# Routed-expert slot pipeline: weights picked into SBUF by the Vector engine, transposed up-projection, routing weight applied at evacuation

A Trainium2 kernel in raw Bass, reviewed for correctness before it was run.

## The reference

~~~python
import numpy as np
import jax
import jax.numpy as jnp
def _softmax(x, axis=-1):
    return jax.nn.softmax(x, axis=axis)
def _gelu(x):
    return jax.nn.gelu(x, approximate=True)
def _silu(x):
    return jax.nn.silu(x)
def _sigmoid(x):
    return jax.nn.sigmoid(x)
def _layernorm(x, axis=-1, eps=1e-05):
    m = jnp.mean(x, axis=axis, keepdims=True)
    v = jnp.var(x, axis=axis, keepdims=True)
    return (x - m) / jnp.sqrt(v + eps)
def _scatter_add(tgt, idx, src, axis=0):
    return tgt.at[idx].add(src)
def _segment_sum(src, seg, n):
    return jax.ops.segment_sum(src, seg, n)
kernel_name = 'mk_xattn_ffn_d1_seqx_r8_cd3f0d'
def setup_inputs(seed: int=0):
    np.random.seed(seed)
    _w = jnp.asarray
    def _rec_inputs():
        import jax
        import jax.numpy as jnp
        _rk = jax.random.key(seed)
        x = -0.000125 + 0.9999 * jax.random.normal(jax.random.fold_in(_rk, 1), (4, 256, 256), jnp.float32)
        _lenS = 256 - jax.random.randint(jax.random.fold_in(_rk, 7), (4,), 0, max(1, 256 // 4) + 1, jnp.int32)
        _lenS2 = 256 - jax.random.randint(jax.random.fold_in(_rk, 8), (4,), 0, max(1, 256 // 4) + 1, jnp.int32)
        itok_BxS_13_99985 = jax.random.randint(jax.random.fold_in(_rk, 11), (4, 256), 13, 99986, jnp.int32)
        _ctx_2048P = jax.random.normal(jax.random.fold_in(_rk, 12), (4, 16, 256), jnp.float32)
        _ctx_2048c = jax.random.dirichlet(jax.random.fold_in(_rk, 512), 0.3 * jnp.ones((16,), jnp.float32), (4, 256))
        _ctx_2048t = jnp.einsum('bsk,bkd->bsd', _ctx_2048c, _ctx_2048P)
        _ctx_2048t = _ctx_2048t * jax.lax.rsqrt(jnp.mean(jnp.square(_ctx_2048t)) + 1e-12) * 0.953939
        ctx_2048 = 6.82029e-06 + 0.0200006 * (_ctx_2048t + 0.3 * jax.random.normal(jax.random.fold_in(_rk, 612), (4, 256, 256), jnp.float32))
        return (x, itok_BxS_13_99985, ctx_2048)
    x, itok_BxS_13_99985, ctx_2048 = _rec_inputs()
    def _L0_xattn_setup():
        import jax, jax.numpy as jnp
        import numpy as np
        B, S, D = (4, 512, 256)
        E = 4
        F = 1024 // E
        VOCAB = 12500
        key = jax.random.key(seed)
        k1, k2, k3, k4, k5 = jax.random.split(key, 5)
        hidden_states = jax.random.normal(k1, (B, S, D), dtype=jnp.float32)
        token_ids = jax.random.randint(k2, (B, S), 0, VOCAB, dtype=jnp.int64)
        Wg = jax.random.normal(k3, (E, F, D), dtype=jnp.float32) * 0.02
        Wu = jax.random.normal(k4, (E, F, D), dtype=jnp.float32) * 0.02
        Wd = jax.random.normal(k5, (E, D, F), dtype=jnp.float32) * 0.02
        return {'hidden_states': hidden_states, 'token_ids': token_ids, 'Wg': Wg, 'Wu': Wu, 'Wd': Wd}
    _L0_xattn_all = _L0_xattn_setup()
    _L0_xattn_in = {k: v for k, v in _L0_xattn_all.items() if k in ()}
    del _L0_xattn_all
    def _L0_ffn_setup():
        import jax, jax.numpy as jnp
        import numpy as np
        HIDDEN = 256
        MOE_INTER = 128
        SHARED_INTER = 512
        N_EXPERTS = 16
        TOP_K = 2
        N_GROUP = 4
        TOPK_GROUP = 2
        NORM_TOPK_PROB = True
        ROUTED_SCALING = 1.0
        def relu2(x):
            r = jax.nn.relu(x)
            return r * r
        def _get_topk_indices(scores, e_bias):
            T, E = scores.shape
            s = scores + e_bias[None, :]
            gsz = E // N_GROUP
            group_scores = jax.lax.top_k(s.reshape(T, N_GROUP, gsz), 2)[0].sum(-1)
            group_idx = jax.lax.top_k(group_scores, TOPK_GROUP)[1]
            group_mask = jnp.zeros((T, N_GROUP), dtype=bool).at[jnp.arange(T)[:, None], group_idx].set(True)
            score_mask = jnp.repeat(group_mask, gsz, axis=1)
            masked = jnp.where(score_mask, s, 0.0)
            topk_indices = jax.lax.top_k(masked, TOP_K)[1]
            return jax.lax.stop_gradient(topk_indices)
        def _router(x_flat, router_weight, e_bias):
            logits = jnp.einsum('th,eh->te', x_flat.astype(jnp.float32), router_weight.astype(jnp.float32))
            scores = jax.nn.sigmoid(logits)
            topk_indices = _get_topk_indices(scores, e_bias)
            topk_weights = jnp.take_along_axis(scores, topk_indices, axis=1)
            if NORM_TOPK_PROB:
                topk_weights = topk_weights / (topk_weights.sum(-1, keepdims=True) + 1e-20)
            return (topk_indices, topk_weights * ROUTED_SCALING)
        key = jax.random.key(seed)
        ks = jax.random.split(key, 6)
        s = 0.02
        hidden_states = jax.random.normal(ks[0], (1, 256, HIDDEN), dtype=jnp.float32)
        router_weight = jax.random.normal(ks[1], (N_EXPERTS, HIDDEN), dtype=jnp.float32) * s
        e_bias = jnp.zeros((N_EXPERTS,), dtype=jnp.float32)
        w_up = jax.random.normal(ks[2], (N_EXPERTS, HIDDEN, MOE_INTER), dtype=jnp.float32) * s
        w_down = jax.random.normal(ks[3], (N_EXPERTS, MOE_INTER, HIDDEN), dtype=jnp.float32) * s
        shared_up = jax.random.normal(ks[4], (HIDDEN, SHARED_INTER), dtype=jnp.float32) * s
        shared_down = jax.random.normal(ks[5], (SHARED_INTER, HIDDEN), dtype=jnp.float32) * s
        return {'hidden_states': hidden_states, 'router_weight': router_weight, 'e_bias': e_bias, 'w_up': w_up, 'w_down': w_down, 'shared_up': shared_up, 'shared_down': shared_down}
    _L0_ffn_all = _L0_ffn_setup()
    _L0_ffn_in = {k: v for k, v in _L0_ffn_all.items() if k in ('router_weight', 'e_bias', 'w_up', 'w_down', 'shared_up', 'shared_down')}
    del _L0_ffn_all
    return {'x': x, 'itok_BxS_13_99985': itok_BxS_13_99985, 'ctx_2048': ctx_2048, 'L0_ffn_router_weight': _L0_ffn_in['router_weight'], 'L0_ffn_e_bias': _L0_ffn_in['e_bias'], 'L0_ffn_w_up': _L0_ffn_in['w_up'], 'L0_ffn_w_down': _L0_ffn_in['w_down'], 'L0_ffn_shared_up': _L0_ffn_in['shared_up'], 'L0_ffn_shared_down': _L0_ffn_in['shared_down']}
def reference(x, itok_BxS_13_99985, ctx_2048, L0_ffn_router_weight, L0_ffn_e_bias, L0_ffn_w_up, L0_ffn_w_down, L0_ffn_shared_up, L0_ffn_shared_down):
    import jax
    import jax.numpy as jnp
    def _L0_xattn_ref(hidden_states, token_ids, Wg, Wu, Wd):
        import jax, jax.numpy as jnp
        import numpy as np
        B, S, D = (4, 512, 256)
        E = 4
        F = 1024 // E
        VOCAB = 12500
        tokens_per_expert = VOCAB // E
        tid = jnp.clip(token_ids, 0, VOCAB - 1)
        expert_ids = jnp.minimum(tid // tokens_per_expert, E - 1)
        out = jnp.zeros_like(hidden_states)
        for e in range(E):
            g = jax.nn.silu(jnp.einsum('bsd,fd->bsf', hidden_states, Wg[e]))
            u = jnp.einsum('bsd,fd->bsf', hidden_states, Wu[e])
            y = jnp.einsum('bsf,df->bsd', g * u, Wd[e])
            out = jnp.where((expert_ids == e)[..., None], y, out)
        return out
    def _L0_ffn_ref(hidden_states, router_weight, e_bias, w_up, w_down, shared_up, shared_down):
        import jax, jax.numpy as jnp
        import numpy as np
        HIDDEN = 256
        MOE_INTER = 128
        SHARED_INTER = 512
        N_EXPERTS = 16
        TOP_K = 2
        N_GROUP = 4
        TOPK_GROUP = 2
        NORM_TOPK_PROB = True
        ROUTED_SCALING = 1.0
        def relu2(x):
            r = jax.nn.relu(x)
            return r * r
        def _get_topk_indices(scores, e_bias):
            T, E = scores.shape
            s = scores + e_bias[None, :]
            gsz = E // N_GROUP
            group_scores = jax.lax.top_k(s.reshape(T, N_GROUP, gsz), 2)[0].sum(-1)
            group_idx = jax.lax.top_k(group_scores, TOPK_GROUP)[1]
            group_mask = jnp.zeros((T, N_GROUP), dtype=bool).at[jnp.arange(T)[:, None], group_idx].set(True)
            score_mask = jnp.repeat(group_mask, gsz, axis=1)
            masked = jnp.where(score_mask, s, 0.0)
            topk_indices = jax.lax.top_k(masked, TOP_K)[1]
            return jax.lax.stop_gradient(topk_indices)
        def _router(x_flat, router_weight, e_bias):
            logits = jnp.einsum('th,eh->te', x_flat.astype(jnp.float32), router_weight.astype(jnp.float32))
            scores = jax.nn.sigmoid(logits)
            topk_indices = _get_topk_indices(scores, e_bias)
            topk_weights = jnp.take_along_axis(scores, topk_indices, axis=1)
            if NORM_TOPK_PROB:
                topk_weights = topk_weights / (topk_weights.sum(-1, keepdims=True) + 1e-20)
            return (topk_indices, topk_weights * ROUTED_SCALING)
        orig_shape = hidden_states.shape
        x = hidden_states.reshape(-1, HIDDEN)
        T = x.shape[0]
        topk_indices, topk_weights = _router(x, router_weight, e_bias)
        combine = jnp.zeros((T, N_EXPERTS), dtype=topk_weights.dtype).at[jnp.arange(T)[:, None], topk_indices].add(topk_weights)
        h1 = jnp.einsum('th,ehi->tei', x, w_up)
        a = relu2(h1) * combine[:, :, None]
        routed = jnp.einsum('tei,eih->th', a, w_down)
        shared = relu2(hidden_states @ shared_up) @ shared_down
        return routed.reshape(orig_shape) + shared
    x = x + _L0_xattn_ref(_layernorm(x, axis=-1), itok_BxS_13_99985, ctx_2048, ctx_2048, ctx_2048)
    x = x + _L0_ffn_ref(_layernorm(x, axis=-1), L0_ffn_router_weight, L0_ffn_e_bias, L0_ffn_w_up, L0_ffn_w_down, L0_ffn_shared_up, L0_ffn_shared_down)
    return x
_drawn_inputs = setup_inputs
def setup_inputs(seed=0):
    import zlib
    import numpy as np
    out = dict(_drawn_inputs(seed))
    spreads = {'L0_ffn_e_bias': (0.0, 0.334)}
    factors = {'L0_ffn_router_weight': 4.355, 'L0_ffn_w_up': 3.074, 'L0_ffn_w_down': 2.814}
    for name, (base, spread) in spreads.items():
        noise = np.random.default_rng([zlib.crc32(name.encode()), seed]).standard_normal(out[name].shape)
        drawn = base * np.exp(spread * noise) if base else spread * noise
        out[name] = jnp.asarray(drawn.astype(out[name].dtype))
    for name, factor in factors.items():
        out[name] = (out[name] * factor).astype(out[name].dtype)
    return out
~~~

## The kernel before

This version passed the check below.

Parts that the change does not touch are left out, as marked.

~~~python
import concourse.bass as bass
from concourse import mybir
from contextlib import ExitStack
F32, F32R, BF16, I32 = mybir.dt.float32, mybir.dt.float32r, mybir.dt.bfloat16, mybir.dt.int32
ALU, ACT = mybir.AluOpType, mybir.ActivationFunctionType
AXX = mybir.AxisListType.X
P = 128
TOKENS, D = 1024, 256
KB = D // P
NT = TOKENS // P
CHUNKS, CT = 2, 4
CW = CT * P
E1, F1, VOCAB = 4, 256, 12500
PER_EXPERT = VOCAB // E1
E2, F2, K2 = 16, 128, 2
GROUPS, GE = 4, 4
SH = 512
SB = SH // P
EPS = 1e-5
ROW = D + 2
SLOT_TILES = (K2 * TOKENS - E2) // P + E2
OUT_OF_BOUNDS = 4096
CONSTS = 15
NXS = 4
STEPS = CHUNKS * E1
NBLK = 2 * STEPS
NG = 8
FIRST = 7
MAIN = 5
AFTER = FIRST + MAIN * NXS
def build(nc, x, token_ids, ctx_w, router_w, e_bias, w_up, w_down, shared_up, shared_down, out):
    ctx = ExitStack()
    with ctx:
        def sb(name, shape, dt=F32):
            return ctx.enter_context(nc.sbuf_tensor(name, shape, dt))
        def sem(name):
            return ctx.enter_context(nc.semaphore(name))
        slots = nc.dram_tensor("slots", [SLOT_TILES * P, ROW], F32, kind="Internal").ap()
        routed = nc.dram_tensor("routed", [K2 * TOKENS, D], F32, kind="Internal").ap()
        X = sb("X", [P, NT, D])
# ... lines 41 to 44 left out
        XTlo = sb("XTlo", [P, KB, TOKENS], F32R)
        ctx_raw = sb("ctx_raw", [P, E1 * KB, D])
        WThi = sb("WThi", [P, E1, KB, F1], F32R)
        WTlo = sb("WTlo", [P, E1, KB, F1], F32R)
        rw_raw = sb("rw_raw", [P, D])
        RWhi = sb("RWhi", [P, KB, P], F32R)
        RWlo = sb("RWlo", [P, KB, P], F32R)
        bias = sb("bias", [P, E2])
        su_raw = sb("su_raw", [P, KB, SH])
        SUhi = sb("SUhi", [P, KB, SH], F32R)
        SUlo = sb("SUlo", [P, KB, SH], F32R)
        sd_raw = sb("sd_raw", [P, SB, D])
        SDhi = sb("SDhi", [P, SB, D], F32R)
        SDlo = sb("SDlo", [P, SB, D], F32R)
        WU = sb("WU", [P, E2 * KB * F2])
        WD = sb("WD", [P, E2 * D])
        ids = sb("ids", [P, TOKENS], I32)
        code = sb("code", [P, TOKENS], BF16)
        sg = sb("sg", [P, 4, CW])
        sq = sb("sq", [P, 4, CW])
        act1 = sb("act1", [P, 4, CW])
        Ghi = sb("Ghi", [P, NG, CW], F32R)
        Glo = sb("Glo", [P, NG, CW], F32R)
        yTs = sb("yTs", [P, KB, CW])
        logits_T = yTs[0:E2, 0, :]
        stats = sb("stats", [P, NT, 6])
        mv = sb("mv", [P, NT, 2])
        rstd = sb("rstd", [P, NT])
        shift = sb("shift", [P, NT])
        var = sb("var", [P, NT])
        minus_half_var = sb("minus_half_var", [P, NT])
        guess = sb("guess", [P, NT], I32)
        XS = sb("XS", [P, NXS, ROW])
        meta = sb("meta", [P, SLOT_TILES * 2], I32)
        XST = sb("XST", [P, 2, D])
        R = sb("R", [P, 2, F2])
        A = sb("A", [P, 2, F2])
        AT = sb("AT", [P, 2, P])
        Y = ctx_raw[:, 0:NXS, :]
        dest = sb("dest", [P, NXS], I32)
        ident = sb("ident", [P, P])
        before = sb("before", [P, P], BF16)
        ones = sb("ones", [P, P], BF16)
        lower_group = sb("lower_group", [P, GROUPS, GROUPS])
        expert_no = sb("expert_no", [P, E2])
        starts = sb("starts", [P, NT])
        tile_no = sb("tile_no", [1, 32])
        pad_row = sb("pad_row", [P, ROW])
        ones_f = sb("ones_f", [P, E2])
        SC = sb("SC", [P, NT, E2])
        biased = sb("biased", [P, NT, E2])
        def over_ids(at, words):
            return ids[:, at:at + words].bitcast(F32)
        pairs = over_ids(0, 192).rearrange("p (n s) -> p n s", s=6)
        gscore = sb("gscore", [P, NT, GROUPS])
        beats = over_ids(192, 128).rearrange("p (t g o) -> p t g o", g=GROUPS, o=GROUPS)
        ties = over_ids(320, 128).rearrange("p (t g o) -> p t g o", g=GROUPS, o=GROUPS)
        grank = sb("grank", [P, NT, GROUPS])
        masked = sb("masked", [P, NT, E2])
        top = sb("top", [P, NT, 8])
        top_i = sb("top_i", [P, NT, 8], mybir.dt.uint32)
        cand = over_ids(448, 256).rearrange("p (k t e) -> p k t e", k=K2, t=NT)
        hit = sb("hit", [P, K2, NT, E2])
# ... lines 108 to 116 left out
        spot_i = sb("spot_i", [P, K2, NT], I32)
        past = yTs[0:1, 0, :].rearrange("p (n e) -> p n e", e=E2)
        texp = sb("texp", [1, 32])
        texp_i = sb("texp_i", [1, 32], I32)
        misc = [ctx.enter_context(nc.psum_tensor(f"misc{i}", [P, CW], F32)) for i in range(2)]
        H = [ctx.enter_context(nc.psum_tensor(f"H{i}", [P, CW], F32)) for i in range(4)]
        YT = [ctx.enter_context(nc.psum_tensor(f"YT{i}", [P, CW], F32)) for i in range(2)]
        W_BANKS = [H[2], H[3], YT[0], YT[1]]
        x_in = [sem(f"x_in{c}") for c in range(CHUNKS)]
        ids_in, ctx_in, rw_in, bias_in = sem("ids_in"), [sem(f"ctx_in{h}") for h in range(2)], sem("rw_in"), sem("bias_in")
        su_in, sd_in, wu_in, wd_in = sem("su_in"), sem("sd_in"), sem("wu_in"), sem("wd_in")
        pads_out = sem("pads_out")
        consts = sem("consts")
# ... lines 130 to 141 left out
        logits_saved = sem("logits_saved")
        h_ready = sem("h_ready")
        sq_done = sem("sq_done")
        act_ready = sem("act_ready")
        ghi_done, glo_done = sem("ghi_done"), sem("glo_done")
        y_done = sem("y_done")
        yT_saved = sem("yT_saved")
        scored = sem("scored")
        chosen_ready = sem("chosen_ready")
        spots_ready = sem("spots_ready")
        weighed = sem("weighed")
        texp_ready = sem("texp_ready")
        sd_ready = sem("sd_ready")
        sd_added = sem("sd_added")
        rows_out = sem("rows_out")
        xs_in = [sem(f"xs_in{b}") for b in range(NXS)]
        y_out = [sem(f"y_out{b}") for b in range(NXS)]
        xt_ready, xt_saved = sem("xt_ready"), sem("xt_saved")
        up_ready, r_ready, a_ready = sem("up_ready"), sem("r_ready"), sem("a_ready")
        at_ready, at_saved = sem("at_ready"), sem("at_saved")
        down_ready, y_saved = sem("down_ready"), sem("y_saved")
        meta_ready, dest_ready = sem("meta_ready"), sem("dest_ready")
        scatters_begun = sem("scatters_begun")
        back_in = [sem(f"back_in{c}") for c in range(4)]
        out_ready = sem("out_ready")
        out_done = sem("out_done")
        U_X = [[0, 1], [2, 3]]
        U_RW = 4
        U_BACK = [[5, 6], [9, 10]]
        U_X2 = [[7, 8], [13, 14]]
        U_LOGITS = [[11, 12], [15, 16]]
        U_RANK = 17
        SPLITS = [0, 1, 2, 3, 4, 7, 8, 13, 14]
        x_t = x.rearrange("b (s p) d -> p (b s) d", p=P)
        out_t = out.rearrange("b (s p) d -> p (b s) d", p=P)
        routed_t = routed.rearrange("(t p k) d -> p t (k d)", p=P, k=K2)
        slots_t = slots.rearrange("(n p) r -> n p r", p=P)
        block = ctx.enter_context(nc.Block())
        @block.sync
        def _(sp):
# ... lines 182 to 184 left out
            sp.dma_start(sd_raw[:], shared_down.rearrange("(k p) n -> p k n", p=P)).then_inc(sd_in, 16)
            sp.dma_start(WU[:].rearrange("p (e k f) -> p e k f", e=E2, k=KB),
                         w_up.rearrange("e (k p) f -> p e k f", p=P)).then_inc(wu_in, 16)
            sp.dma_start(WD[:].rearrange("p (e d) -> p e d", e=E2),
                         w_down.rearrange("e p d -> p e d")).then_inc(wd_in, 16)
            sp.wait_ge(rows_out, 16 * K2 * NT)
            def load(n, rows_of, b):
                if not (isinstance(n, int) and n < NXS):
                    sp.wait_ge(xt_ready, n - NXS + 1)
                    sp.wait_ge(meta_ready, n - NXS + 1)
                sp.dma_start(XS[:, b, :], rows_of).then_inc(xs_in[b], 16)
            for n in range(NXS):
                load(n, slots_t[n], n)
            with sp.Fori(1, SLOT_TILES // NXS) as i:
                for b in range(NXS):
                    load(NXS * i + b, slots[bass.ds(NXS * P * i + b * P, P), :], b)
            for n in range(SLOT_TILES // NXS * NXS, SLOT_TILES):
                load(n, slots_t[n], n % NXS)
            for b in range(NXS):
                sp.wait_ge(y_out[b], 16 * ((SLOT_TILES - 1 - b) // NXS + 1))
            for q in range(4):
                sp.dma_start(back[:, 2 * q:2 * q + 2, :], routed_t[:, 2 * q:2 * q + 2, :]).then_inc(back_in[q], 16)
# ... lines 207 to 212 left out
        def _(pool):
# ... lines 214 to 217 left out
            const(pool.memset(rw_raw[:], 0.0))
            const(pool.memset(ident[:], 0.0))
            const(pool.memset(before[:], 1.0))
            const(pool.memset(lower_group[:], 1.0))
# ... lines 222 to 224 left out
            pool.wait_ge(consts, n[0])
            const(pool.affine_select(out=ident[:], in_=ident[:], compare_op=ALU.not_equal, fill=1.0, base=0,
                                     pattern=[[-1, P]], channel_multiplier=1))
            const(pool.affine_select(out=before[:], in_=before[:], compare_op=ALU.is_gt, fill=0.0, base=0,
# ... lines 229 to 246 left out
            pool.wait_ge(consts, CONSTS)
            pool.wait_ge(wu_in, 16)
            pool.wait_ge(wd_in, 16)
            pool.dma_start(slots.rearrange("(n p) r -> p n r", p=P),
                           pad_row[:].unsqueeze(1).broadcast_to([P, SLOT_TILES, ROW])).then_inc(pads_out, 16)
            for t in range(NT):
                pool.wait_ge(normed, NT + (t // CT + 1) * CT)
# ... lines 254 to 264 left out
            def scatter(b, n):
                pool.wait_ge(y_saved, n + 1)
                pool.wait_ge(dest_ready, n + 1)
                pool.sem_inc(scatters_begun, 1)
                pool.indirect_dma_start(
                    routed, bass.IndirectOffsetOnAxis(ap=dest[:, b:b + 1], axis=0),
                    Y[:, b, :], None, bounds_check=K2 * TOKENS - 1, oob_is_err=False).then_inc(y_out[b], 16)
            with pool.Fori(0, SLOT_TILES // NXS) as i:
                for b in range(NXS):
# ... lines 274 to 277 left out
        def _(pe):
# ... lines 279 to 282 left out
            def transpose_x(c, kb, u, reader_sem, value):
                bank = use(u)
                pe.wait_ge(reader_sem, value)
                for j in range(CT):
                    last = pe.transpose(bank[:, j * P:(j + 1) * P],
                                        rows_v[:, c * CT + j, 0, kb * P:(kb + 1) * P], ident[:])
                last.then_inc(moved, 1)
            def transpose_w(e):
                for kb in range(KB):
                    for ib in range(KB):
                        last = pe.transpose(W_BANKS[e][:, kb * F1 + ib * P:kb * F1 + (ib + 1) * P],
                                            ctx_raw[:, e * KB + ib, kb * P:(kb + 1) * P], ident[:])
                last.then_inc(w_moved, 1)
            def split_product(dst, pairs_of, sg_check=False):
                terms = [t for (ahi, alo, bhi, blo) in pairs_of for t in ((ahi, bhi), (ahi, blo), (alo, bhi))]
# ... lines 298 to 318 left out
            def project(s):
# ... lines 320 to 325 left out
                for b in range(2):
# ... lines 327 to 329 left out
                    for db in range(KB):
# ... lines 331 to 333 left out
                        for j, (a, gg) in enumerate(terms):
                            last = pe.matmul(YT[db][:], a[:, e, b, w], gg[:, g, :],
                                             start=(e == 0 and b == 0 and j == 0),
                                             stop=(e == E1 - 1 and b == 1 and j == 2))
                last.then_inc(y_done, 1)
            def transpose_back(c):
                for half in range(2):
                    bank = use(U_BACK[c][half])
                    pe.wait_ge(yT_saved, 2 * c + 2)
                    for j in range(2):
                        for db in range(KB):
                            t = 2 * half + j
                            last = pe.transpose(bank[:, j * D + db * P:j * D + (db + 1) * P],
                                                yTs[:, db, t * P:(t + 1) * P], ident[:])
                    last.then_inc(moved, 1)
            def route(c):
                bank = use(U_LOGITS[c][0])
# ... lines 351 to 356 left out
            def route_back(c):
                bank = use(U_LOGITS[c][1])
                pe.wait_ge(logits_saved, c + 1)
                for j in range(CT):
                    last = pe.transpose(bank[:, j * E2:(j + 1) * E2], logits_T[:, j * P:(j + 1) * P],
                                        ident[0:E2, 0:E2])
                last.then_inc(moved, 1)
            def shared_up_blocks(c, blocks):
                for ib in blocks:
# ... lines 366 to 403 left out
            for kb in range(KB):
                last = pe.transpose(bank[:, kb * P:(kb + 1) * P], rw_raw[:, kb * P:(kb + 1) * P], ident[:])
            last.then_inc(moved, 1)
            hidden(4)
            project(2)
# ... lines 409 to 432 left out
            ranks = bank[:, 0:NT * E2]
            pe.matmul(ranks, before[:], chosen[:].rearrange("p t e -> p (t e)"), start=True, stop=False)
            for t in range(NT - 1):
                pe.matmul(bank[:, (t + 1) * E2:NT * E2].rearrange("p (t e) -> p t e", e=E2), ones[:],
                          chosen[:, t:t + 1, :].broadcast_to([P, NT - 1 - t, E2]),
                          start=False, stop=(t == NT - 2))
            for t in range(NT):
                last = pe.matmul(bank[:, NT * E2:(NT + 1) * E2], ones[:], chosen[:, t, :],
                                 start=(t == 0), stop=(t == NT - 1))
            last.then_inc(moved, 1)
            shared_up_blocks(1, (3,))
            shared_down_tiles(0)
            shared_down_tiles(1)
            def slot_transpose(base, k):
                n = base + k
                pe.wait_ge(xs_in[k % NXS], NXS * n + (16 - NXS * (k % NXS)))
                if not (isinstance(base, int) and n < 2):
                    pe.wait_ge(xt_saved, n - 1)
                for kb in range(KB):
                    last = pe.transpose(misc[k % 2][:, kb * P:(kb + 1) * P],
                                        XS[:, k % NXS, kb * P:(kb + 1) * P], ident[:])
                last.then_inc(xt_ready, 1)
            def experts(n, count):
                return nc.values_load_multi_w_load_instructions(
                    texp_i[0:1, bass.ds(n, count)], engines=[mybir.EngineType.PE], min_val=0, max_val=E2 - 1,
                    skip_runtime_bounds_check_because="a count of experts, clamped to E2 - 1 where it is made")[1]
            def slot_up(base, k, e):
                n = base + k
                pe.wait_ge(xt_saved, n + 1)
                if not (isinstance(base, int) and n < 2):
                    pe.wait_ge(r_ready, n - 1)
                for kb in range(KB):
                    last = pe.matmul(H[k % 2][:, 0:F2], XST[:, k % 2, kb * P:(kb + 1) * P],
                                     WU[:, bass.ds(e * (KB * F2) + kb * F2, F2)],
                                     start=(kb == 0), stop=(kb == KB - 1))
                last.then_inc(up_ready, 1)
            def slot_act_transpose(base, k):
                n = base + k
                pe.wait_ge(a_ready, n + 1)
                if not (isinstance(base, int) and n < 2):
                    pe.wait_ge(at_saved, n - 1)
                pe.transpose(H[2 + k % 2][:, 0:P], A[:, k % 2, :], ident[:]).then_inc(at_ready, 1)
            def slot_down(base, k, e):
                n = base + k
                pe.wait_ge(at_saved, n + 1)
                if not (isinstance(base, int) and n < 2):
                    pe.wait_ge(y_saved, n - 1)
                pe.matmul(YT[k % 2][:, 0:D], AT[:, k % 2, :], WD[:, bass.ds(e * D, D)],
                          start=True, stop=True).then_inc(down_ready, 1)
            pe.wait_ge(misc_free, U_RANK + 1)
            pe.wait_ge(sd_added, NT)
            pe.wait_ge(sq_done, NBLK + CHUNKS * SB)
            pe.wait_ge(wu_in, 16)
            pe.wait_ge(wd_in, 16)
            pe.wait_ge(texp_ready, 1)
            def slot_step(base, k, e_this, e_down):
                if isinstance(base, int) and base + k >= SLOT_TILES:
                    e_this = None
                if e_this is not None:
                    slot_up(base, k, e_this)
                if not (isinstance(base, int) and not 0 <= base + k - 1 < SLOT_TILES):
                    slot_act_transpose(base, k - 1)
                if e_down is not None:
                    slot_down(base, k - 2, e_down)
                if not (isinstance(base, int) and base + k + 2 >= SLOT_TILES):
                    slot_transpose(base, k + 2)
            slot_transpose(0, 0)
            slot_transpose(0, 1)
            e = experts(0, FIRST)
            for n in range(FIRST):
                slot_step(0, n, e[n], e[n - 2] if n >= 2 else None)
            with pe.Fori(0, MAIN) as i:
                e = experts(NXS * i + (FIRST - 2), NXS + 2)
                for j in range(NXS):
                    slot_step(NXS * i, FIRST + j, e[j + 2], e[j])
            e = experts(AFTER - 2, SLOT_TILES - AFTER + 2)
            for n in range(AFTER, SLOT_TILES + 2):
                j = n - AFTER
                slot_step(0, n, e[j + 2] if n < SLOT_TILES else None, e[j])
        @block.scalar
        def _(act):
            for h in range(2):
                act.dma_start(ctx_raw[:, h * E1:(h + 1) * E1, :],
                              ctx_w.rearrange("e (b p) d -> p (e b) d", p=P)[:, h * E1:(h + 1) * E1, :]
                              ).then_inc(ctx_in[h], 16)
            act.dma_start(ids[:], token_ids.rearrange("(o b) s -> o (b s)", o=1).broadcast_to([P, TOKENS])
                          ).then_inc(ids_in, 16)
            act.wait_ge(consts, 1)
            act.dma_start(rw_raw[0:E2, :], router_w).then_inc(rw_in, 16)
            act.dma_start(bias[:], e_bias.rearrange("(o e) -> o e", o=1).broadcast_to([P, E2])
                          ).then_inc(bias_in, 16)
            def split_hi(u, dst):
                act.wait_ge(moved, u + 1)
                src = misc[u % 2][:]
                if len(dst.shape) == 3:
                    src = misc[u % 2][:, 0:dst.shape[1] * dst.shape[2]].rearrange("p (k n) -> p k n", k=dst.shape[1])
                nc.scalar.activation(dst, src, ACT.Copy).then_inc(hi_done, 1)
            def x_hi(c, uses):
                for kb in range(KB):
                    split_hi(uses[kb], XThi[:, kb, c * CW:(c + 1) * CW])
            def take(n, func):
                act.wait_ge(h_ready, n + 1)
                if n >= 4:
                    act.wait_ge(act_ready, n - 3)
                i = nc.scalar.activation(sg[:, n % 4, :], H[n % 4][:], func)
                if func == ACT.Relu:
                    i.then_inc(sq_done, 1)
                    return
                nc.scalar.activation(sq[:, n % 4, :], H[n % 4][:], ACT.Square).then_inc(sq_done, 1)
            def act_hi(n):
                act.wait_ge(act_ready, n + 1)
                if n >= NG:
                    act.wait_ge(y_done, (n - NG) // 2 + 1)
                nc.scalar.activation(Ghi[:, n % NG, :], act1[:, n % 4, :], ACT.Copy).then_inc(ghi_done, 1)
            def take_step(s):
                for b in range(2):
# ... lines 549 to 552 left out
            def save_y(c):
                act.wait_ge(y_done, E1 * (c + 1))
                if c:
                    act.wait_ge(moved, U_BACK[c - 1][1] + 1)
                for db in range(KB):
                    nc.scalar.activation(yTs[:, db, :], YT[db][:], ACT.Copy).then_inc(yT_saved, 1)
            def apply_norm(call, tiles=CT):
                c = call % CHUNKS
                act.wait_ge(stats_ready, call + 1)
                for t in range(c * CT, c * CT + tiles):
                    nc.scalar.activation(rows_v[:, t, 0, 0:D], X[:, t, :], ACT.Identity, bias=shift[:, t:t + 1],
                                         scale=rstd[:, t:t + 1]).then_inc(normed, 1)
            def w_hi(e):
                act.wait_ge(w_moved, e + 1)
                nc.scalar.activation(WThi[:, e], W_BANKS[e][:].rearrange("p (k n) -> p k n", k=KB),
                                     ACT.Copy).then_inc(whi_done, 1)
            def scores(c):
                act.wait_ge(moved, U_LOGITS[c][1] + 1)
                nc.scalar.activation(SC[:, c * CT:(c + 1) * CT, :],
                                     misc[U_LOGITS[c][1] % 2][:, 0:CT * E2].rearrange("p (t e) -> p t e", e=E2),
# ... lines 573 to 602 left out
            for ib in range(2):
                take(NBLK + ib, ACT.Relu)
            apply_norm(3, 2)
            for ib in range(2, SB):
                take(NBLK + ib, ACT.Relu)
            scores(0)
            x_hi(1, U_X2[1])
            scores(1)
            for ib in range(SB):
                act_hi(NBLK + ib)
            for ib in range(SB):
                take(NBLK + SB + ib, ACT.Relu)
            for ib in range(SB):
                act_hi(NBLK + SB + ib)
            def slot_save_x(base, k):
                n = base + k
                act.wait_ge(xt_ready, n + 1)
                if not (isinstance(base, int) and n < 2):
                    act.wait_ge(up_ready, n - 1)
                nc.scalar.activation(XST[:, k % 2, :], misc[k % 2][:, 0:D], ACT.Copy).then_inc(xt_saved, 1)
            def slot_relu(base, k):
                n = base + k
                act.wait_ge(up_ready, n + 1)
                if not (isinstance(base, int) and n < 2):
                    act.wait_ge(a_ready, n - 1)
                nc.scalar.activation(R[:, k % 2, :], H[k % 2][:, 0:F2], ACT.Relu).then_inc(r_ready, 1)
            def slot_save_y(base, k):
                n = base + k
                act.wait_ge(down_ready, n + 1)
                if not (isinstance(base, int) and n < NXS):
                    act.wait_ge(y_out[k % NXS], NXS * n - NXS * (k % NXS))
                nc.scalar.activation(Y[:, k % NXS, :], YT[k % 2][:, 0:D], ACT.Copy).then_inc(y_saved, 1)
            def slot_step(base, k):
                at = (lambda m: 0 <= base + m < SLOT_TILES) if isinstance(base, int) else (lambda m: True)
                if at(k):
                    slot_relu(base, k)
                if at(k - 2):
                    slot_save_y(base, k - 2)
                if at(k + 2):
                    slot_save_x(base, k + 2)
            slot_save_x(0, 0)
            slot_save_x(0, 1)
            for n in range(FIRST):
                slot_step(0, n)
            with act.Fori(0, MAIN) as i:
                for k in range(FIRST, FIRST + NXS):
                    slot_step(NXS * i, k)
            for n in range(AFTER, SLOT_TILES + 2):
                slot_step(0, n)
        @block.vector
        def _(dve):
            chain = [0]
            def then(ins):
                chain[0] += 1
                ins.then_inc(dve_chain, 1)
            def settle():
                dve.wait_ge(dve_chain, chain[0])
            def link(ins):
                then(ins)
                settle()
            V = nc.vector
            def apply_norm(t):
                V.tensor_scalar(rows_v[:, t, 0, 0:D], X[:, t, :], mv[:, t, 0:1], rstd[:, t:t + 1], ALU.subtract,
                                ALU.mult).then_inc(normed, 1)
            def norm(c):
                ts_ = range(c * CT, (c + 1) * CT)
# ... lines 669 to 675 left out
                y = rstd[:, cs]
                then(V.tensor_scalar(minus_half_var[:, cs], mv[:, cs, 1], EPS, -0.5, ALU.add, ALU.mult))
                link(V.tensor_scalar(var[:, cs], mv[:, cs, 1], EPS, None, ALU.add))
                link(V.tensor_scalar(guess[:, cs], var[:, cs].bitcast(I32), 1, None, ALU.arith_shift_right))
                link(V.tensor_scalar(y.bitcast(I32), guess[:, cs], -1.0, float(0x5F3759DF), ALU.mult, ALU.add))
                for _ in range(3):
                    link(V.tensor_tensor(var[:, cs], y, y, ALU.mult))
                    link(V.tensor_tensor(var[:, cs], var[:, cs], minus_half_var[:, cs], ALU.mult))
                    link(V.scalar_tensor_tensor(out=y, in0=var[:, cs], scalar=1.5, in1=y, op0=ALU.add, op1=ALU.mult))
                V.scalar_tensor_tensor(out=shift[:, cs], in0=mv[:, cs, 0], scalar=-1.0, in1=y, op0=ALU.mult,
                                       op1=ALU.mult).then_inc(stats_ready, 1)
            def w_lo(e):
                dve.wait_ge(whi_done, e + 1)
# ... lines 689 to 696 left out
            def x_lo(c, uses):
                for kb in range(KB):
                    cw = slice(c * CW, (c + 1) * CW)
                    split_lo(uses[kb], XThi[:, kb, cw], XTlo[:, kb, cw])
            def encode(c):
                if c == 0:
                    dve.wait_ge(ids_in, 16)
                cw = slice(c * CW, (c + 1) * CW)
                link(V.tensor_scalar(code[:, cw], ids[:, cw], float(PER_EXPERT), None, ALU.is_ge))
                for e in range(2, E1):
                    link(V.scalar_tensor_tensor(out=code[:, cw], in0=ids[:, cw], scalar=float(e * PER_EXPERT),
# ... lines 708 to 714 left out
            def act_step(s):
                c, e = divmod(s, E1)
                cw = slice(c * CW, (c + 1) * CW)
                for b in range(2):
                    n = 2 * s + b
# ... lines 720 to 723 left out
                for b in range(2):
# ... lines 725 to 728 left out
                    V.tensor_tensor(act1[:, n % 4, :], sg[:, n % 4, :], sq[:, n % 4, :],
                                    ALU.mult).then_inc(act_ready, 1)
            def lo_step(s):
                for b in range(2):
                    act_lo(2 * s + b)
            def shared_act(n):
                dve.wait_ge(sq_done, n + 1)
                dve.wait_ge(ghi_done, n - 3)
                dve.wait_ge(glo_done, n - 3)
                V.tensor_tensor(act1[:, n % 4, :], sg[:, n % 4, :], sg[:, n % 4, :], ALU.mult).then_inc(act_ready, 1)
            def add_back(c):
                for half in range(2):
# ... lines 741 to 746 left out
            def save_logits(c):
                u = U_LOGITS[c][0]
                dve.wait_ge(moved, u + 1)
                V.tensor_copy(logits_T, misc[u % 2][0:E2, :]).then_inc(misc_free, 1)
                dve.wait_ge(misc_free, u + 1)
                dve.sem_inc(logits_saved, 1)
# ... lines 753 to 863 left out
            link(V.tensor_reduce(tiles_of[:], over[:], AXX, ALU.add))
            link(V.tensor_tensor_scan(tiles_to[:], ones_f[:], tiles_of[:], 0.0, ALU.mult, ALU.add))
            link(V.tensor_tensor(first[:], tiles_to[:], tiles_of[:], ALU.subtract))
            V.scalar_tensor_tensor(out=place[:], in0=first[:].unsqueeze(1).broadcast_to([P, NT, E2]),
                                   scalar=float(P), in1=rank_bank[:, 0:NT * E2].rearrange("p (t e) -> p t e", e=E2),
                                   op0=ALU.mult, op1=ALU.add).then_inc(misc_free, 1)
            dve.wait_ge(misc_free, U_RANK + 1)
            link(V.tensor_tensor(cand[:], hit[:], place[:].unsqueeze(1).broadcast_to([P, K2, NT, E2]), ALU.mult))
            link(V.tensor_reduce(spot[:], cand[:], AXX, ALU.add))
            V.tensor_copy(spot_i[:], spot[:]).then_inc(spots_ready, 1)
# ... lines 874 to 877 left out
            link(V.tensor_reduce(texp[:], past, AXX, ALU.add))
            V.tensor_scalar(texp_i[:], texp[:], float(E2 - 1), None, ALU.min).then_inc(texp_ready, 1)
            def add_shared(t):
                dve.wait_ge(sd_ready, t + 1)
                V.tensor_tensor(X[:, t, :], YT[t % 2][:, 0:D], X[:, t, :], ALU.add).then_inc(sd_added, 1)
            for n in range(NBLK, NBLK + SB):
                shared_act(n)
            for n in range(NBLK, NBLK + SB):
                act_lo(n)
            for n in range(NBLK + SB, NBLK + 2 * SB):
                shared_act(n)
            for n in range(NBLK + SB, NBLK + 2 * SB):
                act_lo(n)
            for t in range(CT):
                add_shared(t)
            for t in range(CT, NT):
                add_shared(t)
            def slot_meta(base, k):
                n = base + k
                dve.wait_ge(xs_in[k % NXS], NXS * n + (16 - NXS * (k % NXS)))
                V.tensor_copy(meta[:, bass.ds(2 * n, 2)], XS[:, k % NXS, D:D + 2].bitcast(I32)
                              ).then_inc(meta_ready, 1)
            def slot_act(base, k):
                n = base + k
                dve.wait_ge(r_ready, n + 1)
                dve.wait_ge(meta_ready, n + 1)
                if not (isinstance(base, int) and n < 2):
                    dve.wait_ge(at_ready, n - 1)
                V.scalar_tensor_tensor(out=A[:, k % 2, :], in0=R[:, k % 2, :],
                                       scalar=meta[:, bass.ds(2 * n, 1)].bitcast(F32),
                                       in1=R[:, k % 2, :], op0=ALU.mult, op1=ALU.mult).then_inc(a_ready, 1)
            def slot_dest(base, k):
                n = base + k
                if not (isinstance(base, int) and n < NXS):
                    dve.wait_ge(y_out[k % NXS], NXS * n - NXS * (k % NXS))
                V.tensor_copy(dest[:, k % NXS:k % NXS + 1], meta[:, bass.ds(2 * n + 1, 1)]).then_inc(dest_ready, 1)
            def slot_save_at(base, k):
                n = base + k
                dve.wait_ge(at_ready, n + 1)
                if not (isinstance(base, int) and n < 2):
                    dve.wait_ge(down_ready, n - 1)
                V.tensor_copy(AT[:, k % 2, :], H[2 + k % 2][:, 0:P]).then_inc(at_saved, 1)
            def slot_step(base, k):
                at = (lambda m: 0 <= base + m < SLOT_TILES) if isinstance(base, int) else (lambda m: True)
                if at(k - 1):
                    slot_save_at(base, k - 1)
                if at(k):
                    slot_act(base, k)
                if at(k - 2):
                    slot_dest(base, k - 2)
                if at(k + 2):
                    slot_meta(base, k + 2)
            slot_meta(0, 0)
            slot_meta(0, 1)
            for n in range(FIRST):
                slot_step(0, n)
            with dve.Fori(0, MAIN) as i:
                for k in range(FIRST, FIRST + NXS):
                    slot_step(NXS * i, k)
            for n in range(AFTER, SLOT_TILES + 2):
                slot_step(0, n)
            for q in range(4):
                tw = slice(2 * q, 2 * q + 2)
                dve.wait_ge(back_in[q], 16)
                link(V.tensor_tensor(X[:, tw, :], X[:, tw, :], back[:, tw, 0:D], ALU.add))
                V.tensor_tensor(X[:, tw, :], X[:, tw, :], back[:, tw, D:2 * D], ALU.add).then_inc(out_ready, 1)
_INS = ["x", "itok_BxS_13_99985", "ctx_2048", "L0_ffn_router_weight", "L0_ffn_e_bias", "L0_ffn_w_up",
        "L0_ffn_w_down", "L0_ffn_shared_up", "L0_ffn_shared_down"]
def kernel(**inputs):
    import numpy as _np
    import concourse.bacc as _bacc
    from concourse import mybir as _mybir
    from concourse.bass_utils import run_bass_kernel_spmd as _run
    nc = _bacc.Bacc("TRN2", target_bir_lowering=False, num_devices=1)
    arrays, args = {}, []
    for name in _INS:
        a = _np.ascontiguousarray(inputs[name])
        arrays[f"in_{name}"] = a
        args.append(nc.dram_tensor(f"in_{name}", a.shape, _mybir.dt.from_np(a.dtype), kind="ExternalInput").ap())
    args.append(nc.dram_tensor("out_0", (4, 256, 256), _mybir.dt.float32, kind="ExternalOutput").ap())
    build(nc, *args)
    r = _run(nc, [arrays], core_ids=[0])
    return r.results[0]["out_0"]
~~~

## The change

The routed-expert stage drops its PE transpose of the activations. The up-projection takes the expert's weights as stationary operand and so gives the hidden activations already transposed. The Vector engine copies each tile's expert weights into two double-buffered slices over the dead `ctx_raw`, so PE needs no expert registers. The routing weight becomes the per-row scale of ScalarE's copy out of PSUM. Each tile then takes one pipeline step fewer, and the logits get a buffer of their own.

~~~diff
--- before.py
+++ after.py
@@ -65,9 +65,9 @@
         act1 = sb("act1", [P, 4, CW])
         Ghi = sb("Ghi", [P, NG, CW], F32R)
         Glo = sb("Glo", [P, NG, CW], F32R)
         yTs = sb("yTs", [P, KB, CW])
-        logits_T = yTs[0:E2, 0, :]
+        logits_T = sb("logits_T", [E2, CW])[:]
         stats = sb("stats", [P, NT, 6])
         mv = sb("mv", [P, NT, 2])
         rstd = sb("rstd", [P, NT])
         shift = sb("shift", [P, NT])
@@ -76,12 +76,13 @@
         guess = sb("guess", [P, NT], I32)
         XS = sb("XS", [P, NXS, ROW])
         meta = sb("meta", [P, SLOT_TILES * 2], I32)
         XST = sb("XST", [P, 2, D])
-        R = sb("R", [P, 2, F2])
-        A = sb("A", [P, 2, F2])
+        R = sb("R", [P, 2, P])
         AT = sb("AT", [P, 2, P])
         Y = ctx_raw[:, 0:NXS, :]
+        WU_now = ctx_raw[:, NXS:NXS + 2, :]
+        WD_now = ctx_raw[:, NXS + 2:NXS + 4, :]
         dest = sb("dest", [P, NXS], I32)
         ident = sb("ident", [P, P])
         before = sb("before", [P, P], BF16)
         ones = sb("ones", [P, P], BF16)
@@ -156,10 +157,10 @@
         rows_out = sem("rows_out")
         xs_in = [sem(f"xs_in{b}") for b in range(NXS)]
         y_out = [sem(f"y_out{b}") for b in range(NXS)]
         xt_ready, xt_saved = sem("xt_ready"), sem("xt_saved")
+        up_picked, down_picked = sem("up_picked"), sem("down_picked")
         up_ready, r_ready, a_ready = sem("up_ready"), sem("r_ready"), sem("a_ready")
-        at_ready, at_saved = sem("at_ready"), sem("at_saved")
         down_ready, y_saved = sem("down_ready"), sem("y_saved")
         meta_ready, dest_ready = sem("meta_ready"), sem("dest_ready")
         scatters_begun = sem("scatters_begun")
         back_in = [sem(f"back_in{c}") for c in range(4)]
@@ -451,65 +452,46 @@
                 for kb in range(KB):
                     last = pe.transpose(misc[k % 2][:, kb * P:(kb + 1) * P],
                                         XS[:, k % NXS, kb * P:(kb + 1) * P], ident[:])
                 last.then_inc(xt_ready, 1)
-            def experts(n, count):
-                return nc.values_load_multi_w_load_instructions(
-                    texp_i[0:1, bass.ds(n, count)], engines=[mybir.EngineType.PE], min_val=0, max_val=E2 - 1,
-                    skip_runtime_bounds_check_because="a count of experts, clamped to E2 - 1 where it is made")[1]
-            def slot_up(base, k, e):
+            def slot_up(base, k):
                 n = base + k
                 pe.wait_ge(xt_saved, n + 1)
+                pe.wait_ge(up_picked, n + 1)
                 if not (isinstance(base, int) and n < 2):
                     pe.wait_ge(r_ready, n - 1)
                 for kb in range(KB):
-                    last = pe.matmul(H[k % 2][:, 0:F2], XST[:, k % 2, kb * P:(kb + 1) * P],
-                                     WU[:, bass.ds(e * (KB * F2) + kb * F2, F2)],
-                                     start=(kb == 0), stop=(kb == KB - 1))
+                    last = pe.matmul(H[k % 2][:, 0:P], WU_now[:, k % 2, kb * F2:(kb + 1) * F2],
+                                     XST[:, k % 2, kb * P:(kb + 1) * P], start=(kb == 0), stop=(kb == KB - 1))
                 last.then_inc(up_ready, 1)
-            def slot_act_transpose(base, k):
+            def slot_down(base, k):
                 n = base + k
                 pe.wait_ge(a_ready, n + 1)
-                if not (isinstance(base, int) and n < 2):
-                    pe.wait_ge(at_saved, n - 1)
-                pe.transpose(H[2 + k % 2][:, 0:P], A[:, k % 2, :], ident[:]).then_inc(at_ready, 1)
-            def slot_down(base, k, e):
-                n = base + k
-                pe.wait_ge(at_saved, n + 1)
+                pe.wait_ge(down_picked, n + 1)
                 if not (isinstance(base, int) and n < 2):
                     pe.wait_ge(y_saved, n - 1)
-                pe.matmul(YT[k % 2][:, 0:D], AT[:, k % 2, :], WD[:, bass.ds(e * D, D)],
+                pe.matmul(YT[k % 2][:, 0:D], AT[:, k % 2, :], WD_now[:, k % 2, :],
                           start=True, stop=True).then_inc(down_ready, 1)
             pe.wait_ge(misc_free, U_RANK + 1)
             pe.wait_ge(sd_added, NT)
             pe.wait_ge(sq_done, NBLK + CHUNKS * SB)
-            pe.wait_ge(wu_in, 16)
-            pe.wait_ge(wd_in, 16)
-            pe.wait_ge(texp_ready, 1)
-            def slot_step(base, k, e_this, e_down):
-                if isinstance(base, int) and base + k >= SLOT_TILES:
-                    e_this = None
-                if e_this is not None:
-                    slot_up(base, k, e_this)
-                if not (isinstance(base, int) and not 0 <= base + k - 1 < SLOT_TILES):
-                    slot_act_transpose(base, k - 1)
-                if e_down is not None:
-                    slot_down(base, k - 2, e_down)
-                if not (isinstance(base, int) and base + k + 2 >= SLOT_TILES):
+            def slot_step(base, k):
+                at = (lambda m: 0 <= base + m < SLOT_TILES) if isinstance(base, int) else (lambda m: True)
+                if at(k):
+                    slot_up(base, k)
+                if at(k - 1):
+                    slot_down(base, k - 1)
+                if at(k + 2):
                     slot_transpose(base, k + 2)
             slot_transpose(0, 0)
             slot_transpose(0, 1)
-            e = experts(0, FIRST)
             for n in range(FIRST):
-                slot_step(0, n, e[n], e[n - 2] if n >= 2 else None)
+                slot_step(0, n)
             with pe.Fori(0, MAIN) as i:
-                e = experts(NXS * i + (FIRST - 2), NXS + 2)
-                for j in range(NXS):
-                    slot_step(NXS * i, FIRST + j, e[j + 2], e[j])
-            e = experts(AFTER - 2, SLOT_TILES - AFTER + 2)
-            for n in range(AFTER, SLOT_TILES + 2):
-                j = n - AFTER
-                slot_step(0, n, e[j + 2] if n < SLOT_TILES else None, e[j])
+                for k in range(FIRST, FIRST + NXS):
+                    slot_step(NXS * i, k)
+            for n in range(AFTER, SLOT_TILES + 1):
+                slot_step(0, n)
         @block.scalar
         def _(act):
             for h in range(2):
                 act.dma_start(ctx_raw[:, h * E1:(h + 1) * E1, :],
@@ -624,21 +606,23 @@
                 n = base + k
                 act.wait_ge(up_ready, n + 1)
                 if not (isinstance(base, int) and n < 2):
                     act.wait_ge(a_ready, n - 1)
-                nc.scalar.activation(R[:, k % 2, :], H[k % 2][:, 0:F2], ACT.Relu).then_inc(r_ready, 1)
+                nc.scalar.activation(R[:, k % 2, :], H[k % 2][:, 0:P], ACT.Relu).then_inc(r_ready, 1)
             def slot_save_y(base, k):
                 n = base + k
                 act.wait_ge(down_ready, n + 1)
+                act.wait_ge(meta_ready, n + 1)
                 if not (isinstance(base, int) and n < NXS):
                     act.wait_ge(y_out[k % NXS], NXS * n - NXS * (k % NXS))
-                nc.scalar.activation(Y[:, k % NXS, :], YT[k % 2][:, 0:D], ACT.Copy).then_inc(y_saved, 1)
+                nc.scalar.activation(Y[:, k % NXS, :], YT[k % 2][:, 0:D], ACT.Copy,
+                                     scale=meta[:, bass.ds(2 * n, 1)].bitcast(F32)).then_inc(y_saved, 1)
             def slot_step(base, k):
                 at = (lambda m: 0 <= base + m < SLOT_TILES) if isinstance(base, int) else (lambda m: True)
                 if at(k):
                     slot_relu(base, k)
-                if at(k - 2):
-                    slot_save_y(base, k - 2)
+                if at(k - 1):
+                    slot_save_y(base, k - 1)
                 if at(k + 2):
                     slot_save_x(base, k + 2)
             slot_save_x(0, 0)
             slot_save_x(0, 1)
@@ -646,9 +630,9 @@
                 slot_step(0, n)
             with act.Fori(0, MAIN) as i:
                 for k in range(FIRST, FIRST + NXS):
                     slot_step(NXS * i, k)
-            for n in range(AFTER, SLOT_TILES + 2):
+            for n in range(AFTER, SLOT_TILES + 1):
                 slot_step(0, n)
         @block.vector
         def _(dve):
             chain = [0]
@@ -899,44 +883,59 @@
                               ).then_inc(meta_ready, 1)
             def slot_act(base, k):
                 n = base + k
                 dve.wait_ge(r_ready, n + 1)
-                dve.wait_ge(meta_ready, n + 1)
                 if not (isinstance(base, int) and n < 2):
-                    dve.wait_ge(at_ready, n - 1)
-                V.scalar_tensor_tensor(out=A[:, k % 2, :], in0=R[:, k % 2, :],
-                                       scalar=meta[:, bass.ds(2 * n, 1)].bitcast(F32),
-                                       in1=R[:, k % 2, :], op0=ALU.mult, op1=ALU.mult).then_inc(a_ready, 1)
+                    dve.wait_ge(down_ready, n - 1)
+                V.tensor_tensor(AT[:, k % 2, :], R[:, k % 2, :], R[:, k % 2, :], ALU.mult).then_inc(a_ready, 1)
             def slot_dest(base, k):
                 n = base + k
                 if not (isinstance(base, int) and n < NXS):
                     dve.wait_ge(y_out[k % NXS], NXS * n - NXS * (k % NXS))
                 V.tensor_copy(dest[:, k % NXS:k % NXS + 1], meta[:, bass.ds(2 * n + 1, 1)]).then_inc(dest_ready, 1)
-            def slot_save_at(base, k):
-                n = base + k
-                dve.wait_ge(at_ready, n + 1)
+            def experts(n, count):
+                return nc.values_load_multi_w_load_instructions(
+                    texp_i[0:1, bass.ds(n, count)], engines=[mybir.EngineType.DVE], min_val=0, max_val=E2 - 1,
+                    skip_runtime_bounds_check_because="a count of experts, clamped to E2 - 1 where it is made")[1]
+            def pick_up(base, k, e):
+                n = base + k
+                if not (isinstance(base, int) and n < 2):
+                    dve.wait_ge(up_ready, n - 1)
+                V.tensor_copy(WU_now[:, k % 2, :], WU[:, bass.ds(e * (KB * F2), KB * F2)]).then_inc(up_picked, 1)
+            def pick_down(base, k, e):
+                n = base + k
                 if not (isinstance(base, int) and n < 2):
                     dve.wait_ge(down_ready, n - 1)
-                V.tensor_copy(AT[:, k % 2, :], H[2 + k % 2][:, 0:P]).then_inc(at_saved, 1)
-            def slot_step(base, k):
+                V.tensor_copy(WD_now[:, k % 2, :], WD[:, bass.ds(e * D, D)]).then_inc(down_picked, 1)
+            def slot_step(base, k, e1, e2):
                 at = (lambda m: 0 <= base + m < SLOT_TILES) if isinstance(base, int) else (lambda m: True)
-                if at(k - 1):
-                    slot_save_at(base, k - 1)
                 if at(k):
                     slot_act(base, k)
-                if at(k - 2):
-                    slot_dest(base, k - 2)
                 if at(k + 2):
+                    pick_up(base, k + 2, e2)
                     slot_meta(base, k + 2)
-            slot_meta(0, 0)
-            slot_meta(0, 1)
+                if at(k - 1):
+                    slot_dest(base, k - 1)
+                if at(k + 1):
+                    pick_down(base, k + 1, e1)
+            dve.wait_ge(wu_in, 16)
+            dve.wait_ge(wd_in, 16)
+            dve.wait_ge(texp_ready, 1)
+            e = experts(0, FIRST + 2)
+            for n in range(2):
+                pick_up(0, n, e[n])
+                slot_meta(0, n)
+            pick_down(0, 0, e[0])
             for n in range(FIRST):
-                slot_step(0, n)
+                slot_step(0, n, e[n + 1], e[n + 2])
             with dve.Fori(0, MAIN) as i:
-                for k in range(FIRST, FIRST + NXS):
-                    slot_step(NXS * i, k)
-            for n in range(AFTER, SLOT_TILES + 2):
-                slot_step(0, n)
+                e = experts(NXS * i + (FIRST + 1), NXS + 1)
+                for j in range(NXS):
+                    slot_step(NXS * i, FIRST + j, e[j], e[j + 1])
+            e = experts(AFTER + 1, SLOT_TILES - AFTER - 1) + (None, None, None)
+            for n in range(AFTER, SLOT_TILES + 1):
+                j = n - AFTER
+                slot_step(0, n, e[j], e[j + 1])
             for q in range(4):
                 tw = slice(2 * q, 2 * q + 2)
                 dve.wait_ge(back_in[q], 16)
                 link(V.tensor_tensor(X[:, tw, :], X[:, tw, :], back[:, tw, 0:D], ALU.add))
~~~

## The check

The check is the build for the chip, then a run in the instruction-level simulator with its race detector on. The run must end, and the outputs must be finite and agree with the reference within bounds. The ways it can end:

A. it passes
B. a data race: two accesses to the same memory (SBUF, PSUM or DRAM) that nothing orders, a PSUM bank conflict among them
C. a semaphore race: a wait that different increments can meet, or an increment or clear that is not ordered with a wait and can change what the wait sees
D. deadlock or hang: instructions wait on each other for ever, whether the build finds the cycle, the simulator stops, or the run times out
E. NaN or inf turns up in an output or on the way
F. wrong values: finite, but they differ from the reference by more than the check allows
G. a read of memory that was never written or still holds another tile's data, or an access out of bounds
H. the build refuses the kernel: no space, an operand or instruction that the hardware rules do not allow, or a check of the builder such as low-precision accumulation
I. the chip stops the program with an error

## The review, before the run

Sizes: `SLOT_TILES` = 31, `FIRST` = 7, the loop covers n = 7..26, `AFTER` = 27, and the tail runs to n = 31.

**Algebra and layout.** `WU_now[:, k%2, kb*F2:...]` is [h, f] and XST is [h, slot], so H holds [f, slot]. The square in AT is then the right lhsT for `WD_now` [f, d]. Scaling Y rows by the weight equals scaling the activations before a linear map. Pad rows stay finite. Safe.

**Expert indices.** The prologue loads 0..8 and uses up to `e[8]`. The loop loads 8+4i..12+4i, and `e[j]`, `e[j+1]` match k+1 and k+2. The tail loads 28..30 plus three Nones, six entries for j+1 ≤ 5. `+ (None, None, None)` needs the helper to return a tuple; nothing shown proves it.

**WU_now / WD_now.** `pick_up(n)` waits `up_ready >= n-1`, so `slot_up(n-2)` is done. `pick_down(n)` waits `down_ready >= n-1`. PE waits `up_picked` and `down_picked` at n+1. The old `ctx_raw` reads by `transpose_w` reach the Vector engine through `w_moved` and `whi_done`. Safe.

**PSUM.** H[k%2] is guarded by `r_ready`, YT by `y_saved`, misc by `xt_saved`. H[2] and H[3] fall idle. Safe.

**AT, R, XST, Y, dest.** AT waits `down_ready` n-1, R waits `a_ready` n-1, XST waits `up_ready` n-1, and Y and dest wait `y_out`. Safe.

**Deadlock.** At step n PE runs up(n), down(n-1), transpose(n+2). down(n-1) needs act(n-1) and pick_down(n-1), from Vector steps n-1 and n-2. `pick_down(n+1)` needs down(n-1), which needs nothing from Vector step n. `meta(n+2)` needs a load gated by meta(n-2) and transpose(n-2). No cycle. Each new semaphore gets 31 increments from one engine.

**Space.** `logits_T` adds 2 KiB per partition and removing A frees 1 KiB. The visible tensors plus an estimate for the hidden ones come to about 207.5 of 208 KiB. Tight, probably fits.

**ACT read of meta.** `act.wait_ge(meta_ready, n + 1)` orders it. The scale pointer has a register offset, as the old Vector scalar had.

**Vector read of meta: least trust.** `slot_dest` copies `meta[:, bass.ds(2 * n + 1, 1)]`, which `slot_meta` wrote on the same engine. Formerly `slot_act` waited `dve.wait_ge(meta_ready, n + 1)`, which covered it. That wait is gone and `slot_dest` has none of its own.

The rest of the kernel treats a same-engine read after write as needing a semaphore, as in `link`, `settle` and the wait on `misc_free`. The Trainium skill's VectorE page likewise says that the pipeline drain does not make such a read safe.

For most tiles an indirect chain remains. At step n, `slot_act(n)` waits `r_ready` n+1. That follows up(n), which follows `up_picked` n+1, i.e. `pick_up(n)`, which is issued after `slot_meta(n-1)`. So `dest(n-1)` is ordered for n = 1..30.

At n = 31 there is no `slot_act`, and `dest(30)` must follow `meta(30)`, issued in step 28 just after `pick_up(30)`.
- `act(30)`'s `r_ready` 31 reaches back to `pick_up(30)`, one instruction before `meta(30)`.
- `pick_down(30)`'s `down_ready` 29 reaches `act(28)` and `pick_down(28)`.
- dest(30)'s `y_out[2]` at 112 is scatter(26), which reaches `dest(26)`.
- `meta_ready` 31 is awaited only by ACT's `save_y(30)`, and the Vector engine waits on nothing after that.

No wait proves that `meta(30)` has landed. Several Vector instructions lie between the two, so the values would very likely be right. A detector that goes by semaphore order would still report the pair. It passes if the detector lets distance or in-order execution on one engine count, or if a wait also takes in increments beyond its threshold.

Chances: A 0.35, B 0.46, C 0.02, D 0.03, E 0.01, F 0.02, G 0.02, H 0.08, I 0.01.

Forecast: B

## The result

The version failed with a data race.

~~~text
RaceCondition: Single-core race (core 0)
READ(meta) without proper synchronization with prior op WRITE(meta) which is DVE instruction #407, but this READ is only synchronized with DVE instructions through #406.
Prior Instruction I-2470 : DVE TensorCopy wait:S[xs_in2]>=128 out=[dt.int32@meta_set+60:[[62, 128], [1, 2]]] in=[dt.int32@XS_set+772:[[1032, 128], [1, 2]]]  update:S[meta_ready]++1
Current Instruction I-2492 : DVE TensorCopy wait:S[y_out2]>=112 out=[dt.int32@dest_set+2:[[4, 128], [1, 1]]] in=[dt.int32@meta_set+61:[[62, 128], [1, 1]]]  update:S[dest_ready]++1
~~~

## The repair

A later version passed the same check. Against the failing version:

~~~diff
--- before.py
+++ after.py
@@ -883,18 +883,19 @@
                               ).then_inc(meta_ready, 1)
             def slot_act(base, k):
                 n = base + k
                 dve.wait_ge(r_ready, n + 1)
                 if not (isinstance(base, int) and n < 2):
                     dve.wait_ge(down_ready, n - 1)
                 V.tensor_tensor(AT[:, k % 2, :], R[:, k % 2, :], R[:, k % 2, :], ALU.mult).then_inc(a_ready, 1)
             def slot_dest(base, k):
                 n = base + k
+                dve.wait_ge(meta_ready, n + 1)
                 if not (isinstance(base, int) and n < NXS):
                     dve.wait_ge(y_out[k % NXS], NXS * n - NXS * (k % NXS))
                 V.tensor_copy(dest[:, k % NXS:k % NXS + 1], meta[:, bass.ds(2 * n + 1, 1)]).then_inc(dest_ready, 1)
             def experts(n, count):
                 return nc.values_load_multi_w_load_instructions(
                     texp_i[0:1, bass.ds(n, count)], engines=[mybir.EngineType.DVE], min_val=0, max_val=E2 - 1,
                     skip_runtime_bounds_check_because="a count of experts, clamped to E2 - 1 where it is made")[1]
             def pick_up(base, k, e):
                 n = base + k
~~~

## Why

The fault is that `slot_dest` reads `meta` without waiting for the write of `meta`.

**What the change removed.** In the passing version `slot_act` held `dve.wait_ge(meta_ready, n + 1)`, because it used the routing weight from `meta` as its scalar. `slot_dest` for the same tile came two steps later on the Vector engine and was covered by that wait. The change moved the weight to `slot_save_y` on ScalarE and moved the wait with it: `act.wait_ge(meta_ready, n + 1)`. `slot_dest` kept its read `meta[:, bass.ds(2 * n + 1, 1)]` on the Vector engine and got no wait.

**Which tile the message names.**
- The write goes to `meta_set+60`. That is 2 · 30, so it is `slot_meta` for n = 30. Its wait `xs_in2 >= 128` agrees: 4 · 30 + (16 − 4 · 2) = 128.
- The read is at `meta_set+61`, which is 2 · 30 + 1, and it writes `dest_set+2`. Its wait `y_out2 >= 112` agrees: 4 · 30 − 4 · 2 = 112.

Both belong to the last of the 31 tiles.

**Why only the last tile is reported.** `slot_dest(n)` runs in step n+1. In that step `slot_act(n+1)` comes first and waits for `r_ready` n+2. That value needs `slot_up(n+1)`, which waits for `up_picked` n+2, and so needs `pick_up(n+1)`. The Vector engine issues `pick_up(n+1)` after `slot_meta(n)`. So tiles 0 to 29 are ordered by accident, through a neighbour's weights.

In step 31 `at(31)` is false, so there is no `slot_act`. The furthest wait the engine has made is `slot_act(30)`'s on `r_ready` 31, and it reaches back to `pick_up(30)`. In step 28 that instruction stands directly before `slot_meta(30)`. This fits the message: the write is #407 and the read is synchronized only "through #406". The other waits of the tail reach less far. `down_ready` 29 goes back to `slot_act(28)` and `pick_down(28)`, and `y_out[2]` at 112 goes back to the scatter of tile 26.

Seven Vector instructions lie between the write and the read: `slot_dest(27)`, `pick_down(29)`, `slot_act(29)`, `slot_dest(28)`, `pick_down(30)`, `slot_act(30)` and `slot_dest(29)`. The checker gives that distance no weight.

**The repair.** It is one line in `slot_dest`: `dve.wait_ge(meta_ready, n + 1)`. Only `slot_meta` raises `meta_ready`, once per tile and in tile order, so n+1 means that tile n's copy is complete. For n = 30 the wait is for 31, which only the write named in the message can supply. It adds no deadlock, since `slot_meta(n)` is issued in step n−2 (tiles 0 and 1 before step 0) and `slot_dest(n)` in step n+1. This is a real order between writer and reader, so it cures the fault rather than hiding it. It also replaces the accidental cover of the other tiles by a direct one.

The diff has no other changed line. The picked weights, the transposed product, the scale on ScalarE and the separate `logits_T` stayed as they were and passed.

**Not settled.** Whether the failing version's values would have been right is not shown, since the detector stopped the run first. That #406 is `pick_up(30)` is read from the code order; the tool does not print that instruction.

## On a chip

Harm on a chip is unlikely here. The Trainium skill's VectorE page says that a back-to-back read after write on that engine can return stale data, but that one intervening Vector operation removed the effect in its measurements, and the code places seven between these two. No chip run is shown; a stale row number could send rows of the last tile to a wrong place or drop them.

## The review in hindsight

The review was right in letter, place and tile. It asked which reader of `meta` had lost its wait when `dve.wait_ge(meta_ready, n + 1)` left `slot_act`, and found `slot_dest`.

The deciding step was not to stop at the indirect chain through `r_ready` and `up_picked`, but to run it to the end of the tail: "At n = 31 there is no `slot_act`". From there it derived that the last wait reaches `pick_up(30)`, "one instruction before `meta(30)`". The tool reported exactly that distance, #406 against #407.

One doubt it kept was whether the detector would let distance on one engine count. The existing `link` and `settle` pattern, which it cited, already pointed to the answer. Its two build worries, the tuple from the helper and the tight space, did not stop the build.

## What to carry to other kernels

When a wait is deleted because its own operand moved to another engine, list every later instruction on the old engine that was relying on it, same-engine reads included. Here the race detector did not accept program order or distance on the Vector engine as an order between a write and a read. If an indirect chain seems to cover the gap, follow it into the pipeline's last steps, where the instruction that carried the chain may no longer be issued.
